# A change to a kernel

A Trainium2 kernel in Tile for eight cores. Each change is traced through the code before it is run; then its result is given, and at the end why.

## The inputs

From the reference program:

~~~python
kernel_name = 'mk_decoder_postln_d1_seqx_r4_8a495b'
~~~

The reference program's inputs, by name, type and shape, before any split over the cores:

~~~text
x: bfloat16 [4, 512, 256]
ctx_1024: bfloat16 [4, 1601, 256]
L0_attn_in_proj_w: bfloat16 [768, 256]
L0_attn_in_proj_b: bfloat16 [768]
L0_attn_out_proj_w: bfloat16 [256, 512]
L0_attn_out_proj_b: bfloat16 [256]
L0_attn_dyn_w: bfloat16 [240, 256]
L0_attn_dyn_b: bfloat16 [240]
L0_xattn_w_q: bfloat16 [256, 1024]
L0_xattn_w_kv: bfloat16 [256, 2048]
L0_xattn_w_out: bfloat16 [1024, 256]
L0_xattn_b_out: bfloat16 [256]
L0_ffn_Wg: bfloat16 [256, 8]
L0_ffn_W1: bfloat16 [8, 256, 512]
L0_ffn_b1: bfloat16 [8, 512]
L0_ffn_W2: bfloat16 [8, 512, 256]
L0_ffn_b2: bfloat16 [8, 256]
~~~

## The kernel

This version passes the check below.

~~~python
import concourse.bass as bass
import concourse.tile as tile
from concourse import mybir
from concourse.masks import make_identity
from concourse.kernels.custom_comms.mesh import tile_mesh_allgather_device
F32 = mybir.dt.float32
BF = mybir.dt.bfloat16
AF = mybir.ActivationFunctionType
ALU = mybir.AluOpType
AX = mybir.AxisListType
PSUM = bass.MemoryType.PSUM
EPS = 1e-5
L_MIN = 1e-15
L_MAX = 1e15
NK = 1601
NKT = 13
GROUPS = [[0, 1], [2, 3]]
UNITS = [(0, 0), (0, 1), (1, 1), (1, 0)]
ORDER = [(q, o, g) for q in range(2) for o, g in ((0, 0), (1, 0), (1, 1), (0, 1))]
ALL = [list(range(8))]
def input_shard_spec():
    return {
        "x": (None, "hbm", None),
        "ctx_1024": (("core_a", "core_b"), None, None),
    }
def kernel(tc, ins, outs):
    nc = tc.nc
    with (
        tc.tile_pool(name="const", bufs=1) as cp,
        tc.tile_pool(name="work", bufs=2) as wp,
        tc.tile_pool(name="pt", bufs=5) as pp,
        tc.tile_pool(name="ht", bufs=6) as hp_,
        tc.tile_pool(name="psS", bufs=2, space=PSUM) as psS,
        tc.tile_pool(name="psO", bufs=1, space=PSUM) as psO,
        tc.tile_pool(name="psM", bufs=2, space=PSUM) as psM,
    ):
        with tc.manual_schedule(engines={mybir.EngineType.PE, mybir.EngineType.SP, mybir.EngineType.Pool}):
            body(tc, nc, ins, outs, cp, wp, pp, hp_, psS, psO, psM)
def body(tc, nc, ins, outs, cp, wp, pp, hp_, psS, psO, psM):
    out = outs[0]
    x = ins["x"]
    ctx = ins["ctx_1024"]
    act = nc.scalar.copy
    dve = nc.vector.tensor_copy
    ident = cp.tile([128, 128], BF, name="ident")
    make_identity(nc, ident[:])
    ones0 = cp.tile([128, 128], BF, name="ones0")
    nc.vector.memset(ones0[:], 0.0)
    nc.vector.memset(ones0[0:1, :], 1.0)
    wsrc = cp.tile([128, 512], BF, name="wsrc")
    nc.vector.memset(wsrc[:], 0.0)
    brow = cp.tile([128, 1584], BF, name="brow")
    nc.vector.memset(brow[:], 0.0)
    epst = cp.tile([128, 1], F32, name="epst")
    nc.vector.memset(epst[:], EPS)
    p_pool = nc.gpsimd.partition_id()
    xT = cp.tile([128, 2, 1024], BF, name="xT")
    xTo = cp.tile([128, 2, 256], BF, name="xTo")
    xo = cp.tile([128, 2, 256], BF, name="xo")
    wiT = cp.tile([128, 2, 768], BF, name="wiT")
    dyT = cp.tile([128, 2, 304], BF, name="dyT")
    woT = cp.tile([128, 4, 256], BF, name="woT")
    cT = cp.tile([128, 2, 1616], BF, name="cT")
    dysel = cp.tile([64, 256], BF, name="dysel")
    clast = cp.tile([1, 256], BF, name="clast")
    wo = cp.tile([128, 2, 512], BF, name="wo")
    wop = cp.tile([128, 2, 512], BF, name="wop")
    bvp = cp.tile([128, 2], BF, name="bvp")
    wkv = cp.tile([128, 2, 1024], BF, name="wkv")
    wq = cp.tile([128, 2, 512], BF, name="wq")
    wout = cp.tile([128, 8, 256], BF, name="wout")
    wg = cp.tile([128, 2, 8], BF, name="wg")
    w1 = cp.tile([128, 2, 8, 512], BF, name="w1")
    w2 = cp.tile([128, 4, 8, 256], BF, name="w2")
    b1n = cp.tile([32, 128], BF, name="b1n")
    b2 = cp.tile([128, 256], BF, name="b2")
    dw = ins["L0_attn_dyn_w"]
    db = ins["L0_attn_dyn_b"]
    bi = ins["L0_attn_in_proj_b"]
    p_act = nc.scalar.partition_id()
    t_act = p_act // 2
    h_act = p_act % 2
    t_pool = p_pool // 2
    wkvv = ins["L0_xattn_w_kv"][:, :].rearrange("(k p) (a h c) -> p k a h c", p=128, a=2, h=2)
    nc.sync.dma_start_transpose(cT[:, :, 0:1600], ctx[0, 0:1600, :])
    nc.sync.dma_start_transpose(wiT[:], ins["L0_attn_in_proj_w"][:, :])
    nc.sync.dma_start_transpose(xT[:], x[:, :, :].flatten_outer_dims())
    nc.sync.dma_start_transpose(dyT[:, :, 0:240], dw[:, :])
    for k in range(2):
        nc.scalar.dma_start(wkv[:, k, 0:512], wkvv[:, k, 0, bass.ds(h_act, 1), :])
    nc.scalar.dma_start(xo[:], x[bass.ds(t_act, 1), :, :].rearrange("o (q p) c -> p (o q) c", p=128))
    nc.scalar.dma_start(dysel[:], dw[:, :].rearrange("(h k) c -> h k c", k=15)[:, bass.ds(7 - t_act, 4), :])
    nc.scalar.preload_act_table_set("natural_log_exp_and_others")
    nc.gpsimd.dma_start(bvp[:], bi[512:768].rearrange("(c p) -> p c", p=128))
    nc.gpsimd.dma_start(brow[0:1, 0:768], bi[:].unsqueeze(0))
    nc.gpsimd.dma_start(brow[0:1, 768:1008], db[:].unsqueeze(0))
    nc.gpsimd.dma_start(
        brow[0:1, 1008:1072].rearrange("p (h k) -> p h k", k=4),
        db[:].rearrange("(h k) -> h k", k=15)[:, bass.ds(7 - t_pool, 4)].unsqueeze(0),
    )
    for k in range(2):
        nc.gpsimd.dma_start(wkv[:, k, 512:1024], wkvv[:, k, 1, bass.ds(p_pool % 2, 1), :])
    nc.gpsimd.dma_start(wo[:], ins["L0_attn_out_proj_w"][:, :].rearrange("(a p) c -> p a c", p=128))
    nc.sync.dma_start(clast[:], ctx[0, 1600:1601, :])
    nc.sync.dma_start(brow[0:1, 1072:1328], ins["L0_attn_out_proj_b"][:].unsqueeze(0))
    nc.sync.dma_start(brow[0:1, 1328:1584], ins["L0_xattn_b_out"][:].unsqueeze(0))
    h_sp = nc.sync.partition_id() % 2
    wqv = ins["L0_xattn_w_q"][:, :].rearrange("(k p) (h c) -> p k h c", p=128, h=2)
    for k in range(2):
        nc.sync.dma_start(wq[:, k, :], wqv[:, k, bass.ds(h_sp, 1), :])
    woutv = ins["L0_xattn_w_out"][:, :].rearrange("(g k p) c -> p g k c", p=128, g=2)
    nc.sync.dma_start(wout[:, 0:4, :], woutv[:, bass.ds(h_sp, 1), :, :].rearrange("p g k c -> p (g k) c"))
    nc.sync.dma_start(wout[:, 4:8, :], woutv[:, bass.ds(1 - h_sp, 1), :, :].rearrange("p g k c -> p (g k) c"))
    for a in range(2):
        for g in range(2):
            nc.gpsimd.tensor_copy(
                wop[:, a, g * 256 : (g + 1) * 256].rearrange("p (d h) -> p d h", h=16),
                wo[:, a, g * 256 : (g + 1) * 256].rearrange("p (h d) -> p d h", d=16),
            )
    iota8 = cp.tile([128, 8], F32, name="iota8")
    nc.gpsimd.iota(iota8[:], pattern=[[1, 8]], base=0, channel_multiplier=0, allow_small_or_imprecise_dtypes=True)
    vaug = cp.tile([128, NKT, 8, 65], BF, name="vaug")
    nc.gpsimd.memset(vaug[:, 12], 0.0)
    nc.gpsimd.memset(vaug[:, :, :, 64:65], 1.0)
    PR = []
    for i in range(2):
        t = cp.tile([128, 512], BF, name=f"PR{i}")
        nc.gpsimd.memset(t[:], 0.0)
        PR.append(t)
    nc.gpsimd.memset(b2[:], 0.0)
    def ffn_loads():
        nc.sync.dma_start(wg[:], ins["L0_ffn_Wg"][:, :].rearrange("(k p) c -> p k c", p=128))
        nc.sync.dma_start(b1n[:], ins["L0_ffn_b1"][:, :].rearrange("e (k p) -> (e k) p", p=128))
        nc.sync.dma_start(b2[0:8, :], ins["L0_ffn_b2"][:, :])
        for e in range(0, 8, 2):
            for i in range(2):
                nc.sync.dma_start(w1[:, :, e + i, :], ins["L0_ffn_W1"][e + i].rearrange("(k p) h -> p k h", p=128))
            for i in range(2):
                nc.sync.dma_start(w2[:, :, e + i, :], ins["L0_ffn_W2"][e + i].rearrange("(k p) d -> p k d", p=128))
    ffn_loads()
    def transpose(o, i):
        nc.tensor.transpose(o, i, ident[0 : i.shape[0], 0 : i.shape[0]])
    def mtile():
        return psM.tile([128, 512], F32, name="m")
    def mtileb():
        return psM.tile([128, 1024], BF, name="m")
    mm = nc.tensor.matmul
    def warm(n, w=512):
        ps = mtile()
        for i in range(n):
            mm(ps[:, 0:w], ones0[:], wsrc[:, 0:w], start=True, stop=True)
    vTo = cp.tile([128, 2, 256], BF, name="vTo")
    bvf = cp.tile([128, 2], F32, name="bvf")
    lg = [cp.tile([128, 19, 16], F32, name=f"lg{q}") for q in range(2)]
    qd = [cp.tile([128, 16, 16], BF, name=f"qd{q}") for q in range(2)]
    kvd = [cp.tile([128, 4, 2, 16, 16], BF, name=f"kvd{q}") for q in range(2)]
    W = [cp.tile([128, 2, 4, 16], BF, name=f"W{q}") for q in range(2)]
    prods = {}
    x1 = [cp.tile([128, 256], F32, name=f"x1_{q}") for q in range(2)]
    x1T = {(q, o): cp.tile([128, 256], BF, name=f"x1T{q}{o}") for q in range(2) for o in range(2)}
    QT = {u: cp.tile([128, 4, 128], BF, name=f"QT{u[0]}{u[1]}") for u in UNITS}
    KT = cp.tile([128, 4, NK], BF, name="KT")
    On = {u: cp.tile([128, 2, 260], BF, name=f"On{u[0]}{u[1]}") for u in UNITS}
    OT = [cp.tile([128, 8, 128], BF, name=f"OT{q}") for q in range(2)]
    rx = [cp.tile([128, 8, 256], BF, name=f"rx{q}") for q in range(2)]
    rO = [[cp.tile([128, 8, 260], BF, name=f"rO{q}{g}") for g in range(2)] for q in range(2)]
    rY = rx
    Op = [cp.tile([128, 2, 260], BF, name=f"Op{q}") for q in range(2)]
    def exchange(dst, src):
        tile_mesh_allgather_device(tc, dst[:], src, "R p f -> S p R f", replica_groups=ALL)
    def partner(r):
        return r[:].rearrange("p (a b) f -> p a b f", b=2)[:, bass.ds(p_pool // 2, 1), bass.ds(1 - p_pool % 2, 1), :]
    def x1_ex(q):
        exchange(rx[q], x1T[q, 0][:])
        nc.gpsimd.tensor_copy(x1T[q, 1][:].rearrange("p (a b f) -> p a b f", a=1, b=1), partner(rx[q]))
    def O_ex(q, g):
        exchange(rO[q][g], On[q, 1][:, g, :])
        nc.gpsimd.tensor_copy(Op[q][:, g, :].rearrange("p (a b f) -> p a b f", a=1, b=1), partner(rO[q][g]))
    def prep1():
        pst = mtileb()
        for k in range(2):
            for pt in range(2):
                transpose(pst[:, (k * 2 + pt) * 128 : (k * 2 + pt + 1) * 128], xo[:, pt, k * 128 : (k + 1) * 128])
        dve(xTo[:], pst[:, 0:512].rearrange("p (k c) -> p k c", k=2))
    def prep2():
        pst = mtileb()
        for k in range(2):
            transpose(pst[:, k * 64 : (k + 1) * 64], dysel[:, k * 128 : (k + 1) * 128])
        dve(dyT[:, :, 240:304], pst[:, 0:128].rearrange("p (k c) -> p k c", k=2))
    def prep3():
        pst = mtileb()
        for c in range(4):
            for a in range(2):
                transpose(pst[:, c * 256 + a * 128 : c * 256 + (a + 1) * 128], wop[:, a, c * 128 : (c + 1) * 128])
        dve(woT[:], pst[:].rearrange("p (c e) -> p c e", c=4))
    def prep4():
        pst = mtileb()
        for k in range(2):
            transpose(pst[:, 2 * k : 2 * k + 1], clast[:, k * 128 : (k + 1) * 128])
        dve(cT[:, :, 1600:1601], pst[:, 0:4].rearrange("p (k c) -> p k c", k=2)[:, :, 0:1])
    def vproj_own():
        dve(bvf[:], bvp[:])
        ps = mtile()
        for c in range(2):
            for k in range(2):
                mm(ps[:, c * 256 : (c + 1) * 256], wiT[:, k, 512 + c * 128 : 640 + c * 128], xTo[:, k, :], start=(c == 0 and k == 0), stop=(k == 1), skip_group_check=True)
        for c in range(2):
            nc.vector.tensor_scalar(vTo[:, c, :], ps[:, c * 256 : (c + 1) * 256], bvf[:, c : c + 1], None, op0=ALU.add)
    def a_q(q, eng):
        ps = mtile()
        for k in range(2):
            mm(ps[:, 0:256], xTo[:, k, q * 128 : (q + 1) * 128], wiT[:, k, 0:256], start=(k == 0), stop=False)
        mm(ps[:, 0:256], ones0[:], brow[:, 0:256], start=False, stop=True)
        eng(qd[q][:].rearrange("p d h -> p h d"), ps[:, 0:256].rearrange("p (h d) -> p h d", d=16))
    def a_kv(q, s, eng):
        ps = mtile()
        mm(ps[:, 256:512], ones0[:], brow[:, 512:768], start=True, stop=False, skip_group_check=True)
        for k in range(2):
            mm(ps[:], xT[:, k, s * 256 + q * 128 : s * 256 + (q + 1) * 128], wiT[:, k, 256:768], start=False, stop=(k == 1), skip_group_check=True)
        eng(kvd[q][:, s].rearrange("p a d h -> p a h d"), ps[:].rearrange("p (a h d) -> p a h d", a=2, d=16))
    def a_lg(q, eng):
        ps = mtile()
        for k in range(2):
            mm(ps[:, 0:304], vTo[:, k, q * 128 : (q + 1) * 128], dyT[:, k, :], start=(k == 0), stop=False)
        mm(ps[:, 0:304], ones0[:], brow[:, 768:1072], start=False, stop=True)
        eng(lg[q][:, 0:15, :].rearrange("p k h -> p h k"), ps[:, 0:240].rearrange("p (h k) -> p h k", k=15))
        eng(lg[q][:, 15:19, :].rearrange("p k h -> p h k"), ps[:, 240:304].rearrange("p (h k) -> p h k", k=4))
    def a_conv_softmax(q):
        l = lg[q]
        mx = wp.tile([128, 16], F32, name="mx")
        nc.vector.tensor_reduce(mx[:], l[:, 0:15, :].rearrange("p k h -> p h k"), axis=AX.X, op=ALU.max)
        nc.vector.tensor_sub(l[:], l[:], mx[:].unsqueeze(1).to_broadcast([128, 19, 16]))
        nc.scalar.activation(l[:], l[:], AF.Exp)
        zc = wp.tile([128, 16], F32, name="zc")
        nc.vector.tensor_reduce(zc[:], l[:, 0:15, :].rearrange("p k h -> p h k"), axis=AX.X, op=ALU.add)
        nc.vector.reciprocal(zc[:], zc[:])
        nc.vector.tensor_mul(W[q][:, 1], l[:, 15:19, :], zc[:].unsqueeze(1).to_broadcast([128, 4, 16]))
    sct = [cp.tile([128, 4, 16], F32, name=f"sct{q}") for q in range(2)]
    def a_score(q, s):
        prod = wp.tile([128, 256], BF, name="prod")
        nc.vector.tensor_mul(prod[:], kvd[q][:, s, 0].rearrange("p d h -> p (d h)"), qd[q][:].rearrange("p d h -> p (d h)"))
        nc.vector.tensor_reduce(sct[q][:, s], prod[:].rearrange("p (d h) -> p h d", h=16), axis=AX.X, op=ALU.add)
    def a_attn(q):
        sc = sct[q]
        ma = wp.tile([128, 16], F32, name="ma")
        nc.vector.tensor_reduce(ma[:], sc[:].rearrange("p s h -> p h s"), axis=AX.X, op=ALU.max)
        nc.vector.tensor_sub(sc[:], sc[:], ma[:].unsqueeze(1).to_broadcast([128, 4, 16]))
        nc.scalar.activation(sc[:], sc[:], AF.Exp, scale=0.25)
        za = wp.tile([128, 16], F32, name="za")
        nc.vector.tensor_reduce(za[:], sc[:].rearrange("p s h -> p h s"), axis=AX.X, op=ALU.add)
        nc.vector.reciprocal(za[:], za[:])
        nc.vector.tensor_mul(W[q][:, 0], sc[:], za[:].unsqueeze(1).to_broadcast([128, 4, 16]))
    def a_prod(q, g):
        prod = wp.tile([128, 4, 16, 16], BF, name=f"prod2_{g}")
        nc.vector.tensor_mul(prod[:], kvd[q][:, :, 1], W[q][:, g].unsqueeze(2).to_broadcast([128, 4, 16, 16]))
        prods[q, g] = prod
    catT = [cp.tile([128, 4, 128], BF, name=f"catT{q}") for q in range(2)]
    def a_sum(q, g, eng):
        ps = mtile()
        prod = prods[q, g]
        for c in range(2):
            for s in range(4):
                mm(
                    ps[:, c * 128 : (c + 1) * 128],
                    prod[:, s, c * 8 : (c + 1) * 8, :].rearrange("p d h -> p (d h)"),
                    ident[:],
                    start=(c == 0 and s == 0), stop=(s == 3), skip_group_check=True,
                )
        eng(catT[q][:, g * 2 : g * 2 + 2, :], ps[:, 0:256].rearrange("p (c t) -> p c t", c=2))
    def layernorm(y, outs_):
        st = wp.tile([128, 6], F32, name="st")
        mv = wp.tile([128, 2], F32, name="mv")
        rs = wp.tile([128, 1], F32, name="rs")
        nc.vector.bn_stats(st[:], y)
        nc.vector.bn_aggr(mv[:], st[:])
        nc.scalar.activation(rs[:], mv[:, 1:2], AF.Ln, bias=epst[:])
        nc.scalar.activation(rs[:], rs[:], AF.Exp, scale=-0.5)
        for o in outs_:
            nc.vector.tensor_scalar(o, y, mv[:, 0:1], rs[:], op0=ALU.subtract, op1=ALU.mult)
    def a_out(q):
        ps = mtile()
        for c in range(4):
            mm(ps[:, 0:256], catT[q][:, c, :], woT[:, c, :], start=(c == 0), stop=False)
        mm(ps[:, 0:256], ones0[:], brow[:, 1072:1328], start=False, stop=True)
        y = wp.tile([128, 256], F32, name="y1")
        xb = wp.tile([128, 256], BF, name="x1b")
        nc.vector.tensor_add(y[:], ps[:, 0:256], xo[:, q])
        layernorm(y[:], [xb[:], x1[q][:]])
        return xb
    def to_T(dst, src):
        pst = mtileb()
        for k in range(2):
            transpose(pst[:, k * 128 : (k + 1) * 128], src[:, k * 128 : (k + 1) * 128])
        dve(dst, pst[:, 0:256])
    def qproj(u):
        ps = mtile()
        for i in range(4):
            for k in range(2):
                mm(ps[:, i * 128 : (i + 1) * 128], wq[:, k, i * 128 : (i + 1) * 128], x1T[u][:, k * 128 : (k + 1) * 128], start=(i == 0 and k == 0), stop=(k == 1), skip_group_check=True)
        dve(QT[u][:], ps[:].rearrange("p (h t) -> p h t", h=4))
    def kproj(hp, b, eng):
        ps = psS.tile([128, 2, 512], F32, name="s")
        n = 0
        for j in range(2):
            c0 = b * 1024 + j * 512
            m = min(512, NK - c0)
            n += m
            for k in range(2):
                mm(ps[:, j, 0:m], wkv[:, k, hp * 128 : (hp + 1) * 128], cT[:, k, c0 : c0 + m], start=(k == 0), stop=(k == 1))
        eng(KT[:, hp, b * 1024 : b * 1024 + n], ps[:].rearrange("p j c -> p (j c)")[:, 0:n])
    def kproj1(hp, c0):
        n = min(512, NK - c0)
        ps = mtile()
        for k in range(2):
            mm(ps[:, 0:n], wkv[:, k, hp * 128 : (hp + 1) * 128], cT[:, k, c0 : c0 + n], start=(k == 0), stop=(k == 1))
        dve(KT[:, hp, c0 : c0 + n], ps[:, 0:n])
    def vproj(b, eng):
        ps = psS.tile([128, 2, 512], F32, name="s")
        kts = [kt for kt in (2 * b, 2 * b + 1) if kt < NKT]
        n = min(128, NK - kts[0] * 128)
        for j, kt in enumerate(kts):
            for k in range(2):
                mm(ps[0:n, j, :], cT[:, k, kt * 128 : kt * 128 + n], wkv[:, k, 512:1024], start=(k == 0), stop=(k == 1))
        m = len(kts)
        eng(vaug[0:n, kts[0] : kts[0] + m, :, 0:64], ps[0:n, 0:m, :].rearrange("p j (h d) -> p j h d", d=64))
    chunks = []
    for q, o, gi in ORDER:
        u = (q, o)
        grp = GROUPS[gi]
        for hi, hp in enumerate(grp):
            for b in range(3):
                chunks.append((u, gi, [(hp, hi, kt) for kt in range(4 * b, 4 * b + 4)], hi == 0 and b == 0, False))
        chunks.append((u, gi, [(hp, hi, 12) for hi, hp in enumerate(grp)], False, True))
    ptile = {}
    oacc = {}
    def S(g):
        u, gi, items, first, rem = chunks[g]
        n = 65 if rem else 128
        ps = psS.tile([128, 2, 512], F32, name="s")
        for i, (hp, hi, kt) in enumerate(items):
            for j in range(2):
                mm(ps[0:n, j, i * 128 : (i + 1) * 128], KT[64 * j : 64 * j + 64, hp, kt * 128 : kt * 128 + n], QT[u][64 * j : 64 * j + 64, hp, :], start=True, stop=True)
        w = 128 * len(items)
        P = PR[len(oacc) % 2][:].rearrange("p (j w) -> p j w", j=2) if rem else pp.tile([128, 2, 512], BF, name="P")
        nc.scalar.activation(P[0:n, :, 0:w], ps[0:n, :, 0:w], AF.Exp, scale=0.125)
        ptile[g] = P
    def AV(g):
        u, gi, items, first, rem = chunks[g]
        if first:
            oacc[u, gi] = [psO.tile([128, 4, 65], F32, name=f"o{r}") for r in range(2)]
        ot = oacc[u, gi]
        P = ptile[g]
        for i, (hp, hi, kt) in enumerate(items):
            for j in range(2):
                for r in range(2):
                    mm(
                        ot[r][:, hi * 2 + j, :],
                        P[64 * r : 64 * r + 64, j, i * 128 : (i + 1) * 128],
                        vaug[64 * r : 64 * r + 64, kt, hp * 2 + j, :],
                        start=(first and i == 0 and j == 0), stop=rem, skip_group_check=True,
                    )
        if rem:
            osb = wp.tile([128, 4, 65], F32, name="osb")
            rl = wp.tile([128, 4, 1], F32, name="rl")
            dve(osb[:], ot[0][:])
            nc.vector.tensor_add(osb[:], ot[1][:], osb[:])
            nc.vector.reciprocal(rl[:], osb[:, :, 64:65])
            nc.vector.tensor_mul(
                On[u][:, gi, 0:256].rearrange("p (h d) -> p h d", d=64),
                osb[:, :, 0:64],
                rl[:].to_broadcast([128, 4, 64]),
            )
            dve(On[u][:, gi, 256:260], osb[:, :, 64])
    def oT(q, own, g):
        src = On[q, 0] if own else Op[q]
        pst = mtileb()
        for i in range(2):
            transpose(pst[:, i * 128 : (i + 1) * 128], src[:, g, i * 128 : (i + 1) * 128])
        o = (0 if own else 4) + 2 * g
        dve(OT[q][:, o : o + 2, :], pst[:, 0:256].rearrange("p (h t) -> p h t", t=128))
    b1T = cp.tile([128, 32], F32, name="b1T")
    x2T = [cp.tile([128, 256], BF, name=f"x2T{q}") for q in range(2)]
    x2 = [cp.tile([128, 256], F32, name=f"x2_{q}") for q in range(2)]
    score = [cp.tile([128, 8], F32, name=f"score{q}") for q in range(2)]
    scb = [cp.tile([128, 128], BF, name=f"scb{q}") for q in range(2)]
    acc = [cp.tile([128, 256], F32, name=f"acc{q}") for q in range(2)]
    yo = [cp.tile([128, 256], BF, name=f"yo{q}") for q in range(2)]
    for q in range(2):
        nc.gpsimd.memset(scb[q][:], 0.0)
    hTs = {}
    x2bs = {}
    def f_b1():
        pst = mtileb()
        transpose(pst[:, 0:32], b1n[:])
        dve(b1T[:], pst[:, 0:32])
    y2p = [cp.tile([128, 256], F32, name=f"y2p{q}") for q in range(2)]
    def f_out_a(q, slots):
        ps = mtile()
        for i, hp in enumerate(slots):
            mm(ps[:, 0:256], OT[q][:, hp, :], wout[:, hp, :], start=(i == 0), stop=False)
        mm(ps[:, 0:256], ones0[:], brow[:, 1328:1584], start=False, stop=True)
        nc.vector.tensor_add(y2p[q][:], ps[:, 0:256], x1[q][:])
    def f_out_b(q, slots):
        ps = mtile()
        for i, hp in enumerate(slots):
            mm(ps[:, 0:256], OT[q][:, hp, :], wout[:, hp, :], start=(i == 0), stop=(i == len(slots) - 1))
        y = wp.tile([128, 256], F32, name="y2")
        xb = wp.tile([128, 256], BF, name="x2b")
        nc.vector.tensor_add(y[:], ps[:, 0:256], y2p[q][:])
        layernorm(y[:], [xb[:], x2[q][:]])
        x2bs[q] = xb
    def f_gate(q):
        ps = mtile()
        for k in range(2):
            mm(ps[:, 0:8], x2T[q][:, k * 128 : (k + 1) * 128], wg[:, k, :], start=(k == 0), stop=(k == 1))
        gl = wp.tile([128, 8], F32, name="gl")
        dve(gl[:], ps[:, 0:8])
        m8 = wp.tile([128, 8], F32, name="m8")
        ix = wp.tile([128, 8], mybir.dt.uint32, name="ix")
        nc.vector.max(m8[:], gl[:])
        nc.vector.max_index(ix[:], m8[:], gl[:])
        ixf = wp.tile([128, 2], F32, name="ixf")
        dve(ixf[:], ix[:, 0:2])
        dd = wp.tile([128, 2], F32, name="dd")
        nc.vector.tensor_sub(dd[:, 1:2], m8[:, 1:2], m8[:, 0:1])
        nc.scalar.activation(dd[:, 1:2], dd[:, 1:2], AF.Exp)
        nc.vector.tensor_scalar(dd[:, 0:1], dd[:, 1:2], 1.0, None, op0=ALU.add)
        nc.vector.reciprocal(dd[:, 0:1], dd[:, 0:1])
        nc.vector.tensor_mul(dd[:, 1:2], dd[:, 1:2], dd[:, 0:1])
        s1 = wp.tile([128, 2, 8], F32, name="s1")
        for i in range(2):
            nc.vector.tensor_scalar(s1[:, i], iota8[:], ixf[:, i : i + 1], dd[:, i : i + 1], op0=ALU.is_equal, op1=ALU.mult)
        nc.vector.tensor_add(score[q][:], s1[:, 0], s1[:, 1])
        dve(scb[q][:, 0:8], score[q][:])
    scTs = {}
    def f_b2(q):
        f_b2a(q)
        f_b2b(q)
    def f_b2a(q):
        pst = mtileb()
        transpose(pst[:, 0:128], scb[q][:])
        scT = wp.tile([128, 128], BF, name="scT")
        dve(scT[:], pst[:, 0:128])
        scTs[q] = scT
    def f_b2b(q):
        scT = scTs[q]
        ps = mtile()
        mm(ps[:, 0:256], scT[:], b2[:], start=True, stop=True)
        nc.vector.tensor_add(acc[q][:], ps[:, 0:256], acc[q][:])
    def f_h(q, e, alloc, eng):
        ps = alloc()
        for m in range(4):
            for k in range(2):
                mm(ps[:, m * 128 : (m + 1) * 128], w1[:, k, e, m * 128 : (m + 1) * 128], x2T[q][:, k * 128 : (k + 1) * 128], start=(m == 0 and k == 0), stop=(k == 1), skip_group_check=True)
        na = {"act": 4, "dve": 0}.get(eng, eng)
        hA = hp_.tile([128, 4, 128], BF, name="hA") if na else None
        hB = hp_.tile([128, 4, 128], BF, name="hB") if na < 4 else None
        for m in range(4):
            b = b1T[:, e * 4 + m : e * 4 + m + 1]
            if m < na:
                nc.scalar.activation(hA[:, m, :], ps[:, m * 128 : (m + 1) * 128], AF.Relu, bias=b)
            else:
                nc.vector.tensor_scalar(hB[:, m, :], ps[:, m * 128 : (m + 1) * 128], b, 0.0, op0=ALU.add, op1=ALU.max)
        hTs[q, e] = [(hA if m < na else hB)[:, m, :] for m in range(4)]
    yps = {}
    def f_ymm(q, e, alloc):
        ps = alloc()
        hT = hTs[q, e]
        for m in range(4):
            mm(ps[:, 0:256], hT[m], w2[:, m, e, :], start=(m == 0), stop=(m == 3))
        yps[q, e] = ps
    def f_yacc(q, e):
        nc.vector.scalar_tensor_tensor(acc[q][:], yps[q, e][:, 0:256], score[q][:, e : e + 1], (x2 if e == 0 else acc)[q][:], op0=ALU.mult, op1=ALU.add)
    def f_y(q, e, alloc):
        f_ymm(q, e, alloc)
        f_yacc(q, e)
    def f_fin(q):
        layernorm(acc[q][:], [yo[q][:]])
    ov = out[:, :, :].rearrange("t (h q p) c -> p (t h) q c", h=2, p=128)
    def finish(q):
        f_fin(q)
        finish_ex(q)
    def finish_ex(q):
        exchange(rY[q], yo[q][:])
        nc.sync.dma_start(ov[:, 0:4, q, :], rY[q][:, 0:4, :])
        nc.sync.dma_start(ov[:, 4:8, q, :], rY[q][:, 4:8, :])
    okt = cp.tile([128, 2, 2, 8], BF, name="okt")
    rF = cp.tile([128, 8, 32], BF, name="rF")
    ones = cp.tile([128, 1], BF, name="ones")
    nc.gpsimd.memset(ones[:], 1.0)
    flag = cp.tile([1, 1], mybir.dt.int32, name="flag")
    def g_check(q):
        for o, t in ((0, On[q, 0]), (1, Op[q])):
            lo = wp.tile([128, 2, 4], BF, name="lo")
            hi = wp.tile([128, 2, 4], BF, name="hi")
            nc.gpsimd.tensor_scalar(lo[:], t[:, :, 256:260], L_MIN, None, op0=ALU.is_gt)
            nc.gpsimd.tensor_scalar(hi[:], t[:, :, 256:260], L_MAX, None, op0=ALU.is_lt)
            nc.gpsimd.tensor_mul(okt[:, q, o, :].rearrange("p (g h) -> p g h", g=2), lo[:], hi[:])
    def g_exchange():
        exchange(rF, okt[:].rearrange("p q o h -> p (q o h)"))
    def g_flag():
        cntb = wp.tile([128, 1], BF, name="cntb")
        pc = mtile()
        for i in range(2):
            mm(pc[:, 0:1], rF[:].rearrange("p r f -> p (r f)")[:, i * 128 : (i + 1) * 128], ones[:], start=(i == 0), stop=(i == 1))
        dve(cntb[:], pc[:, 0:1])
        ps = mtile()
        mm(ps[0:1, 0:1], ones[:], cntb[:], start=True, stop=True)
        nc.vector.tensor_scalar(flag[:], ps[0:1, 0:1], 128.0 * 256.0, None, op0=ALU.is_lt)
    def redo():
        Pf = kvd[0][:].rearrange("p s a d h -> p (s a d h)")
        PT = kvd[1][:].rearrange("p s a d h -> p (s a d h)")
        h = nc.sync.partition_id() % 2
        for s in range(2):
            if s == 1:
                for k in range(2):
                    nc.sync.dma_start(wq[:, k, :], wqv[:, k, bass.ds(1 - h, 1), :])
                    for a in range(2):
                        nc.sync.dma_start(wkv[:, k, a * 512 : (a + 1) * 512], wkvv[:, k, a, bass.ds(1 - h, 1), :])
                for hp in range(4):
                    for b in range(2):
                        kproj(hp, b, act)
                for b in range(7):
                    vproj(b, act)
                for q in range(2):
                    qproj((q, 0))
            for q in range(2):
                for hp in range(4):
                    for j in range(2):
                        pss = []
                        mx = wp.tile([128, 2], F32, name="rmx")
                        for b in range(2):
                            ps = psS.tile([128, 2, 512], F32, name="s")
                            n = 0
                            for i in range(2):
                                c0 = b * 1024 + i * 512
                                m = min(512, NK - c0)
                                n += m
                                mm(ps[:, i, 0:m], QT[q, 0][64 * j : 64 * j + 64, hp, :], KT[64 * j : 64 * j + 64, hp, c0 : c0 + m], start=True, stop=True)
                            f = ps[:].rearrange("p i c -> p (i c)")[:, 0:n]
                            nc.vector.tensor_reduce(mx[:, b : b + 1], f, axis=AX.X, op=ALU.max)
                            pss.append((f, n))
                        nm = wp.tile([128, 1], F32, name="rnm")
                        nc.vector.tensor_reduce(nm[:], mx[:], axis=AX.X, op=ALU.max)
                        nc.vector.tensor_scalar(nm[:], nm[:], -0.125, None, op0=ALU.mult)
                        for b, (f, n) in enumerate(pss):
                            nc.scalar.activation(Pf[:, b * 1024 : b * 1024 + n], f, AF.Exp, bias=nm[:], scale=0.125)
                        for b in range(0, NKT, 4):
                            pst = mtileb()
                            nb = min(4, NKT - b)
                            for i in range(nb):
                                n = min(128, NK - (b + i) * 128)
                                nc.tensor.transpose(pst[0:n, i * 128 : (i + 1) * 128], Pf[:, (b + i) * 128 : (b + i) * 128 + n], ident[:])
                            n = min(128, NK - b * 128)
                            dve(PT[0:n, b * 128 : (b + nb) * 128], pst[0:n, 0 : nb * 128])
                        po = psO.tile([128, 65], F32, name="o0")
                        for kt in range(NKT):
                            n = min(128, NK - kt * 128)
                            mm(po[:], PT[0:n, kt * 128 : (kt + 1) * 128], vaug[0:n, kt, hp * 2 + j, :], start=(kt == 0), stop=(kt == NKT - 1))
                        rl = wp.tile([128, 1], F32, name="rrl")
                        nc.vector.reciprocal(rl[:], po[:, 64:65])
                        g, c = divmod(hp * 128 + j * 64, 256)
                        nc.vector.tensor_scalar(On[q, 0][:, g, c : c + 64], po[:, 0:64], rl[:], None, op0=ALU.mult)
                for g in range(2):
                    pst = mtileb()
                    for i in range(2):
                        transpose(pst[:, i * 128 : (i + 1) * 128], On[q, 0][:, g, i * 128 : (i + 1) * 128])
                    o = s * 4 + g * 2
                    dve(OT[q][:, o : o + 2, :], pst[:, 0:256].rearrange("p (h t) -> p h t", t=128))
        for q in range(2):
            f_out_a(q, (0, 1, 2, 3))
            f_out_b(q, (4, 5, 6, 7))
            to_T(x2T[q][:], x2bs[q])
            f_gate(q)
            for e in range(8):
                f_h(q, e, mtile, "act")
                f_y(q, e, mtile)
            f_b2(q)
            finish(q)
    warm(14)
    kproj(0, 0, act)
    prep1()
    kproj(1, 0, act)
    a_q(0, act)
    vproj_own()
    kproj(2, 0, dve)
    prep2()
    for s in range(4):
        a_kv(0, s, act)
        a_score(0, s)
    a_lg(0, act)
    a_attn(0)
    a_prod(0, 0)
    a_conv_softmax(0)
    a_prod(0, 1)
    prep4()
    kproj(0, 1, act)
    vproj(0, act)
    kproj(1, 1, act)
    vproj(1, act)
    vproj(2, act)
    prep3()
    vproj(3, act)
    a_sum(0, 0, act)
    a_sum(0, 1, act)
    vproj(4, dve)
    a_out_xb = a_out(0)
    vproj(5, act)
    kproj(2, 1, act)
    vproj(6, act)
    to_T(x1T[0, 0][:], a_out_xb)
    x1_ex(0)
    kproj(3, 0, act)
    qproj((0, 0))
    fill = {}
    def at(g, fn, *a):
        fill.setdefault(g, []).append((fn, a))
    state = {}
    cs = list(range(0, NK, 512))
    at(0, a_lg, 1, dve)
    at(0, a_q, 1, dve)
    at(1, a_conv_softmax, 1)
    at(2, a_kv, 1, 0, dve)
    at(4, qproj, (0, 1))
    at(6, a_kv, 1, 1, dve)
    at(6, a_kv, 1, 2, dve)
    at(8, a_kv, 1, 3, dve)
    at(8, kproj1, 3, cs[2])
    for s in range(4):
        at((2, 6, 6, 8)[s], a_score, 1, s)
    at(9, a_attn, 1)
    at(9, a_prod, 1, 1)
    at(9, a_prod, 1, 0)
    at(10, kproj1, 3, cs[3])
    at(10, oT, 0, True, 0)
    at(14, a_sum, 1, 1, dve)
    at(14, a_sum, 1, 0, dve)
    at(18, lambda: state.__setitem__("xb", a_out(1)))
    at(18, f_b1)
    at(19, O_ex, 0, 0)
    at(22, lambda: to_T(x1T[1, 0][:], state["xb"]))
    at(22, O_ex, 0, 1)
    at(22, x1_ex, 1)
    at(24, qproj, (1, 0))
    at(26, oT, 0, False, 0)
    at(30, qproj, (1, 1))
    at(30, oT, 0, False, 1)
    at(32, oT, 0, True, 1)
    at(34, f_out_a, 0, (0, 1, 4, 5, 6, 7))
    at(34, f_out_b, 0, (2, 3))
    at(38, lambda: to_T(x2T[0][:], x2bs[0]))
    at(39, f_gate, 0)
    for e in range(5):
        at(40 + 2 * e + (e > 3), f_h, 0, e, mtile, "dve")
        if e < 4:
            at(45 + 2 * e, f_y, 0, e, mtile)
    at(42, oT, 1, True, 0)
    at(44, O_ex, 1, 0)
    at(49, oT, 1, False, 0)
    at(50, O_ex, 1, 1)
    at(50, g_check, 0)
    at(51, f_out_a, 1, (0, 1, 4, 5))
    at(54, oT, 1, False, 1)
    NCH = len(chunks)
    def tail():
        def otile(r):
            return lambda: psO.tile([128, 256], F32, name=f"o{r}")
        def stile():
            return psS.tile([128, 512], F32, name="s")
        with tc.manual_schedule(engines={mybir.EngineType.DVE, mybir.EngineType.Activation}):
            AV(NCH - 1)
            f_h(0, 5, stile, "act")
            f_h(0, 6, stile, "act")
            oT(1, True, 1)
            f_out_b(1, (6, 7, 2, 3))
            f_ymm(0, 4, otile(0))
            f_ymm(0, 5, otile(1))
            f_ymm(0, 6, mtile)
            to_T(x2T[1][:], x2bs[1])
            f_yacc(0, 4)
        f_yacc(0, 5)
        f_yacc(0, 6)
        g_check(1)
        g_exchange()
        def halloc(e):
            if e % 2 == 0:
                return lambda: psS.tile([128, 512], F32, name="s")
            return mtile
        def yalloc(e):
            if e == 5 or e == 7:
                return stile
            return lambda: psO.tile([128, 256], F32, name=f"o{(0, 1, 0, 1, 0, 0, 1, 0)[e]}")
        f_h(1, 0, halloc(0), 2)
        f_gate(1)
        f_h(1, 1, halloc(1), "act")
        f_h(0, 7, halloc(2), "act")
        f_b2a(0)
        f_h(1, 2, halloc(3), "act")
        f_y(0, 7, otile(1))
        f_h(1, 3, halloc(2), 3)
        f_b2b(0)
        finish(0)
        for e in range(8):
            f_y(1, e, yalloc(e))
            if e < 4:
                f_h(1, e + 4, halloc(e + 4), (3, "act", 3, 2)[e])
            if e == 0:
                f_b2a(1)
            if e == 2:
                f_b2b(1)
        finish(1)
        g_flag()
    S(0)
    S(1)
    pend = []
    for g in range(NCH):
        if g + 2 < NCH:
            S(g + 2)
        if g >= 1:
            pend.append(g - 1)
        early = g >= 1 and chunks[g - 1][4]
        if early:
            for c in pend:
                AV(c)
            pend = []
        for fn, a in fill.pop(g, []):
            fn(*a)
        if not early and not (g > 1 and chunks[g - 1][3]):
            for c in pend:
                AV(c)
            pend = []
    assert not pend
    tail()
    fl = nc.values_load(flag[:], min_val=0, max_val=1)
    with tc.If(fl != 0, preferred_fallthrough_block=False):
        redo()
~~~

## The check

Each version is built for the chip and then run in the instruction-level simulator with its race detector on. The run must end, and the outputs must be finite and agree with the reference within bounds. A version can fail by a data race, a semaphore race, a deadlock, NaN or inf, wrong values, a read of memory that it has not written, or a refusal by the build. The simulator fills memory that was never written with NaN and refuses most reads of bytes that still belong to an earlier tile. Tile gives a tile its slot at its first write; tiles of one tag take their slots in the order in which the code first writes them, while other ready work may be reordered; a deadlock over slots is found when the kernel is built.

## Change 1, to the kernel above

~~~diff
--- before.py
+++ after.py
@@ -61,6 +61,7 @@
     dyT = cp.tile([128, 2, 304], BF, name="dyT")
     woT = cp.tile([128, 4, 256], BF, name="woT")
     cT = cp.tile([128, 2, 1616], BF, name="cT")
+    dyn = cp.tile([120, 2, 256], BF, name="dyn")
     dysel = cp.tile([64, 256], BF, name="dysel")
     clast = cp.tile([1, 256], BF, name="clast")
     wo = cp.tile([128, 2, 512], BF, name="wo")
@@ -77,22 +78,22 @@
     dw = ins["L0_attn_dyn_w"]
     db = ins["L0_attn_dyn_b"]
     bi = ins["L0_attn_in_proj_b"]
+    t_pool = p_pool // 2
+    wkvv = ins["L0_xattn_w_kv"][:, :].rearrange("(k p) (a h c) -> p k a h c", p=128, a=2, h=2)
+    nc.sync.dma_start_transpose(wiT[:], ins["L0_attn_in_proj_w"][:, :])
+    nc.sync.dma_start_transpose(xT[:], x[:, :, :].flatten_outer_dims())
+    nc.sync.dma_start_transpose(cT[:, :, 0:1600], ctx[0, 0:1600, :])
+    nc.scalar.dma_start(dyn[:], dw[:, :].rearrange("(a p) c -> p a c", p=120))
+    nc.scalar.preload_act_table_set("natural_log_exp_and_others")
     p_act = nc.scalar.partition_id()
     t_act = p_act // 2
     h_act = p_act % 2
-    t_pool = p_pool // 2
-    wkvv = ins["L0_xattn_w_kv"][:, :].rearrange("(k p) (a h c) -> p k a h c", p=128, a=2, h=2)
-    nc.sync.dma_start_transpose(cT[:, :, 0:1600], ctx[0, 0:1600, :])
-    nc.sync.dma_start_transpose(wiT[:], ins["L0_attn_in_proj_w"][:, :])
-    nc.sync.dma_start_transpose(xT[:], x[:, :, :].flatten_outer_dims())
-    nc.sync.dma_start_transpose(dyT[:, :, 0:240], dw[:, :])
+    nc.scalar.dma_start(dysel[:], dw[:, :].rearrange("(h k) c -> h k c", k=15)[:, bass.ds(7 - t_act, 4), :])
     for k in range(2):
         nc.scalar.dma_start(wkv[:, k, 0:512], wkvv[:, k, 0, bass.ds(h_act, 1), :])
-    nc.scalar.dma_start(xo[:], x[bass.ds(t_act, 1), :, :].rearrange("o (q p) c -> p (o q) c", p=128))
-    nc.scalar.dma_start(dysel[:], dw[:, :].rearrange("(h k) c -> h k c", k=15)[:, bass.ds(7 - t_act, 4), :])
-    nc.scalar.preload_act_table_set("natural_log_exp_and_others")
+    nc.gpsimd.dma_start(xo[:], x[bass.ds(t_pool, 1), :, :].rearrange("o (q p) c -> p (o q) c", p=128))
+    nc.gpsimd.dma_start(brow[0:1, 0:768], bi[:].unsqueeze(0))
     nc.gpsimd.dma_start(bvp[:], bi[512:768].rearrange("(c p) -> p c", p=128))
-    nc.gpsimd.dma_start(brow[0:1, 0:768], bi[:].unsqueeze(0))
     nc.gpsimd.dma_start(brow[0:1, 768:1008], db[:].unsqueeze(0))
     nc.gpsimd.dma_start(
         brow[0:1, 1008:1072].rearrange("p (h k) -> p h k", k=4),
@@ -185,8 +186,10 @@
     def prep2():
         pst = mtileb()
         for k in range(2):
-            transpose(pst[:, k * 64 : (k + 1) * 64], dysel[:, k * 128 : (k + 1) * 128])
-        dve(dyT[:, :, 240:304], pst[:, 0:128].rearrange("p (k c) -> p k c", k=2))
+            for a in range(2):
+                transpose(pst[:, k * 304 + a * 120 : k * 304 + (a + 1) * 120], dyn[:, a, k * 128 : (k + 1) * 128])
+            transpose(pst[:, k * 304 + 240 : k * 304 + 304], dysel[:, k * 128 : (k + 1) * 128])
+        dve(dyT[:], pst[:, 0:608].rearrange("p (k c) -> p k c", k=2))
     def prep3():
         pst = mtileb()
         for c in range(4):
@@ -577,71 +580,76 @@
                 f_y(q, e, mtile)
             f_b2(q)
             finish(q)
-    warm(14)
-    kproj(0, 0, act)
+    warm(9)
     prep1()
-    kproj(1, 0, act)
+    prep2()
     a_q(0, act)
     vproj_own()
-    kproj(2, 0, dve)
-    prep2()
-    for s in range(4):
+    a_kv(0, 0, act)
+    a_score(0, 0)
+    a_lg(0, act)
+    for s in range(1, 4):
         a_kv(0, s, act)
         a_score(0, s)
-    a_lg(0, act)
+    a_conv_softmax(0)
     a_attn(0)
+    a_prod(0, 1)
     a_prod(0, 0)
-    a_conv_softmax(0)
-    a_prod(0, 1)
+    kproj(0, 0, act)
+    kproj(1, 0, act)
     prep4()
     kproj(0, 1, act)
+    kproj(1, 1, act)
+    prep3()
     vproj(0, act)
-    kproj(1, 1, act)
     vproj(1, act)
-    vproj(2, act)
-    prep3()
+    a_sum(0, 1, act)
+    a_sum(0, 0, act)
+    a_out_xb = a_out(0)
+    vproj(2, dve)
     vproj(3, act)
-    a_sum(0, 0, act)
-    a_sum(0, 1, act)
-    vproj(4, dve)
-    a_out_xb = a_out(0)
-    vproj(5, act)
-    kproj(2, 1, act)
-    vproj(6, act)
+    vproj(4, act)
     to_T(x1T[0, 0][:], a_out_xb)
     x1_ex(0)
-    kproj(3, 0, act)
+    vproj(5, act)
+    vproj(6, act)
     qproj((0, 0))
     fill = {}
     def at(g, fn, *a):
         fill.setdefault(g, []).append((fn, a))
     state = {}
     cs = list(range(0, NK, 512))
-    at(0, a_lg, 1, dve)
-    at(0, a_q, 1, dve)
-    at(1, a_conv_softmax, 1)
-    at(2, a_kv, 1, 0, dve)
+    at(0, kproj1, 2, cs[0])
+    at(2, kproj1, 2, cs[1])
     at(4, qproj, (0, 1))
-    at(6, a_kv, 1, 1, dve)
-    at(6, a_kv, 1, 2, dve)
-    at(8, a_kv, 1, 3, dve)
-    at(8, kproj1, 3, cs[2])
+    at(6, kproj1, 2, cs[2])
+    at(6, kproj1, 2, cs[3])
+    at(7, a_lg, 1, dve)
+    at(7, a_q, 1, dve)
+    at(8, kproj1, 3, cs[0])
+    at(9, a_kv, 1, 0, dve)
+    at(9, a_conv_softmax, 1)
+    at(10, kproj1, 3, cs[1])
+    at(11, a_kv, 1, 1, dve)
+    at(12, kproj1, 3, cs[2])
+    at(12, kproj1, 3, cs[3])
+    at(13, a_kv, 1, 2, dve)
+    at(14, a_kv, 1, 3, dve)
     for s in range(4):
-        at((2, 6, 6, 8)[s], a_score, 1, s)
-    at(9, a_attn, 1)
-    at(9, a_prod, 1, 1)
-    at(9, a_prod, 1, 0)
-    at(10, kproj1, 3, cs[3])
-    at(10, oT, 0, True, 0)
-    at(14, a_sum, 1, 1, dve)
-    at(14, a_sum, 1, 0, dve)
-    at(18, lambda: state.__setitem__("xb", a_out(1)))
+        at((10, 12, 14, 15)[s], a_score, 1, s)
+    at(15, a_attn, 1)
+    at(15, a_prod, 1, 1)
+    at(15, a_prod, 1, 0)
+    at(16, oT, 0, True, 0)
+    at(20, a_sum, 1, 1, dve)
+    at(21, a_sum, 1, 0, dve)
+    at(22, lambda: state.__setitem__("xb", a_out(1)))
     at(18, f_b1)
     at(19, O_ex, 0, 0)
-    at(22, lambda: to_T(x1T[1, 0][:], state["xb"]))
     at(22, O_ex, 0, 1)
-    at(22, x1_ex, 1)
-    at(24, qproj, (1, 0))
+    at(25, lambda: to_T(x1T[1, 0][:], state["xb"]))
+    at(25, x1_ex, 1)
+    at(25, qproj, (1, 0))
     at(26, oT, 0, False, 0)
     at(30, qproj, (1, 1))
     at(30, oT, 0, False, 1)
~~~

### Trace

1. Hunks in order.
   - New const tile `dyn` [120, 2, 256] BF, 1024 bytes per partition.
   - Loads: the three SP transposes are reordered with `cT` last, and the transpose into `dyT[:, :, 0:240]` is removed. `dyn` is loaded on the scalar queue. `xo` moves from scalar (`t_act`) to gpsimd (`t_pool`). `dysel`, `brow` and `bvp` change order.
   - `prep2` makes all 304 columns of `dyT` through one `mtileb()` of tag "m".
   - The opening sequence is reordered. `kproj(2, 0)`, `kproj(2, 1)` and `kproj(3, 0)` are dropped.
   - The fill table gains `kproj1` for hp 2 and hp 3, and the q=1 attention work moves later.

2. Does `prep2` rebuild the removed 240 columns in the same order? `dw` has 240 rows, and `"(a p) c -> p a c", p=120` puts row a*120+p at partition p. The transpose to `k * 304 + a * 120` gives column a*120+p, which is the row number. The columns are 0–119, 120–239 and 240–303 for k=0, then 304–423, 424–543 and 544–607 for k=1. `dve(dyT[:], pst[:, 0:608]...)` reads exactly these 608, so every element read was written.

3. Are those transposes legal? The input is [120, 128], the identity is `ident[0:120, 0:120]`, and the output is [128, 120] in BF, the same dtype as the input. The tile is 1024 × 2 = 2048 bytes, one bank. The Trainium skill's PSUM page says that a 2-byte transpose writes pairs as one word, so starts and counts should be even. Starts 0, 120, 240, 304, 424, 544 and counts 120 and 64 are all even. It also clears the bank's bits, but nothing accumulates here, so neighbours keep their data.

4. Who writes `dyT` before its reader? `prep2()` is called third, and `a_lg(0, act)` comes later and reads `dyT[:, k, :]`. `dyn` and `dysel` are each filled by one DMA that Tile tracks. Closed.

5. Is `xo` still the own slice? `t_pool = p_pool // 2` is defined above its use, and `p_pool` is read on gpsimd, the issuing queue. The destination shape is unchanged and there is no cast. `p_act` now follows the `dyn` load but precedes its two users.

6. Does the opening read anything early? `prep1` writes `xTo`, then `a_q(0)` and `vproj_own` read it. `a_kv(0, 0)` writes `kvd[0][:, 0]` before `a_score(0, 0)`, and `qd[0]` exists by then. The loop covers s=1..3, then `a_conv_softmax(0)` writes W[0][:, 1] and `a_attn(0)` writes W[0][:, 0] before the two `a_prod`. `prep3` precedes `a_out(0)`. `prep4` writes column 1600 of `cT`. `kproj(0, 0)` reads 0–1023, and `kproj(0, 1)`, the first to reach 1600, comes after `prep4`.

7. Does a score read `KT` for hp 2 or 3 before it is made? `ORDER` gives seven chunks per entry: 0–6 and 7–13 use hp 0 and 1, and 14–20 use hp 2 and 3. `S(14)` is issued at g=12 ahead of that trip's fills. hp 2 is written at 0, 2, 6, 6 for columns 0, 512, 1024, 1536; the last has min(512, 65) = 65 columns. `S(17)`, first of hp 3, is issued at g=15, and hp 3 is written at 8, 10, 12, 12. `S(20)` at g=18 reads tile 12 of both. Every piece precedes its reader.

8. The q=1 chain: `a_lg` and `a_q` at 7, softmax at 9, `a_kv` at 9, 11, 13, 14, `a_score` at 10, 12, 14, 15. In trip 14, `a_kv(1, 3)` and `a_score(1, 2)` touch different s. In trip 15 the score is registered before `a_attn`, then both products. `a_sum` runs at 20 and 21, `a_out` at 22, `to_T` at 25, then `x1_ex(1)` and `qproj((1, 0))`. Chunk 28, first of q=1, is issued at g=26, one trip after `QT[1, 0]`. `qproj((1, 1))` at 30 precedes `S(35)` at g=33. `state["xb"]` is set at 22 and read at 25.

9. Can manual orders on PE and Pool form a cycle? Pool's exchanges run `x1_ex(0)`, `O_ex(0, 0)` at 19, `O_ex(0, 1)` at 22, `x1_ex(1)` at 25. `O_ex(0, 1)` needs AV(20), which runs at g=21 before that trip's fills because the chunk is `rem`. `oT(0, True, 0)` at 16 reads `On[0, 0]` group 0, finished at g=7. Each PE wait points to earlier PE work. In the opening and the fill table, the "m" tiles, `warm`'s apart, are each evacuated by an operation written beside their matmuls. No cycle appears.

10. Is there SBUF room for 1024 more bytes? With 32-byte padding:
   - const up to `b2`, without `dyn`: 72640
   - `iota8` through `W`: 28832, giving 101472
   - `x1` through `rO`: 54176, giving 155648
   - `Op` through `flag`: 14208, giving 169856
   - "P" 10240 and hA/hB 12288, giving 192384
   - work tags 9792 × 2 = 19584, giving 211968
   - with `dyn`: 212992

   The Trainium skill's SBUF page gives 224 − 16, about 208 KiB, which is 212992. The sum just fits, with no byte to spare. Without padding, it is about 800 bytes lower. Any SBUF taken by `make_identity`, by the all-gather helper or for constants is not printed, so no overflow is shown.

11. Are crossbar transposes still one stream? All three remain on SP. The Trainium skill's DMA page names two streams as the corrupting case; only one is used.

12. Forecast: data flow and ordering close everywhere. The riskiest new access is the read of all 304 columns of `dyT`, closed by `dve(dyT[:], pst[:, 0:608]...)`. What remains open is the exact fit in SBUF, where a refusal is possible but not shown. A pass is the likelier result.

Verdict before the run: it passes the check (chance of passing: 69 in 100).

### Result

The version was refused by the build.

~~~text
ValueError: Not enough space for pool "ht" with 12 kb per partition, max_allocated=0 in MemoryType.SB. There was 11.84375 kb per partition left
Pool allocated at kernel.py:37
~~~

## Trying a fix

The message concerns SBUF: pool "ht" asks 12 KB per partition (hA and hB, 6 × 1024 bytes each, 12288), and 11.84375 KB, or 12128 bytes, are left. The shortage is 160 bytes. Change 1 added `dyn = cp.tile([120, 2, 256], BF, name="dyn")`, 1024 bytes, so 864 bytes were spare before it. Step 10 counted an exact fit of 212992; the missing 160 bytes likely belong to allocations that are not printed. A repair must free at least 160 bytes and keep `dyn`. Pool "work" holds two slots each for "y1" and "y2", F32 scratch of 1024 bytes written in `a_out` and `f_out_b` and dead after `layernorm`. Sharing one tag frees 2048 bytes without narrowing or aliasing any loaded tile.

~~~diff
--- before.py
+++ after.py
@@ -408,5 +408,5 @@
         for i, hp in enumerate(slots):
             mm(ps[:, 0:256], OT[q][:, hp, :], wout[:, hp, :], start=(i == 0), stop=(i == len(slots) - 1))
-        y = wp.tile([128, 256], F32, name="y2")
+        y = wp.tile([128, 256], F32, name="y1")
         xb = wp.tile([128, 256], BF, name="x2b")
         nc.vector.tensor_add(y[:], ps[:, 0:256], y2p[q][:])
~~~

The shared tag frees 2048 bytes against a shortage of 160, leaving 1888. The first writes under "y1" come in the order `a_out(0)`, `a_out(1)`, `f_out_b(0)`, `f_out_b(1)`. With two slots, each `f_out_b` waits only for the matching `a_out` scratch, whose readers end in its own `layernorm`, so no slot cycle forms. The remaining risk is a fault in the reordered opening or fill table that the build refusal hid; the trace found none. Chance of passing: 83 in 100.

The patched version passed the check.

The run confirms that the freed bytes let the build finish and that outputs and ordering pass; it does not show who holds the unprinted bytes, and the patched version was not run on a chip. The patch cures the fault and keeps all of change 1. It gives up separate slots for "y2". "each `f_out_b` waits only for the matching `a_out` scratch" leaves out `redo`, whose calls follow earlier `f_out_b` scratch. Moving "x2b" to tag "x1b" would free 1024 bytes, untested.

## Why change 1 failed

The rule is that a pool is refused when it needs more bytes per partition than remain, and each tag of a pool reserves all its buffers while the pool is open, here for the whole kernel, however briefly each is used. Within an open pool, without `offset=`, tiles share slots only under one tag. Before the change these lines were protected only by a margin smaller than the new persistent tile, not by any rule in the code.

On a chip. The build refuses this version, so no program exists and nothing reaches a chip.

The trace in hindsight. Step 10 reached the right place and misjudged it. It closed with "The sum just fits, with no byte to spare" and "no overflow is shown", although the same step names `make_identity`, the all-gather helper and constants as possible holders of unprinted space. A total equal to the limit, beside such holders, should have been the leading fault: one more 32-byte slot is enough for a refusal. The exact shortage could not be read from the code.

Step 12 then ranked a pass above the refusal and named the `dyT` read as the riskiest access. Steps 2, 4 and 7 to 9, on data flow and ordering, hold, and the patched version keeps all of that code.

To carry over. When a change adds a persistent tile to a nearly full SBUF, sum the printed pools in bytes, and treat a total that only equals the limit as a likely refusal if helpers or constants with unprinted use share the space.
